# A change to a kernel

A Trainium2 kernel in raw Bass. Each change is traced through the code before it is run; then its result is given, and at the end why.

## The inputs

From the reference program:

~~~python
kernel_name = 'mk_adj_preln_d2_adj_r2_87eb56'
_drawn_inputs = setup_inputs
def setup_inputs(seed: int=0):
    np.random.seed(seed)
    _w = jnp.asarray
    def _rec_inputs():
        import jax
        import jax.numpy as jnp
        _gk = jax.random.key(seed)
        x = -9.806e-05 + 1 * jax.random.normal(jax.random.fold_in(_gk, 1), (4096, 64), jnp.float32)
        _a = jax.random.bernoulli(jax.random.fold_in(_gk, 2), 0.000488281, (4096, 4096))
        adj = _a.astype(jnp.int32)
        return (x, adj)
    x, adj = _rec_inputs()
    def _L0_gnn_setup():
        import jax, jax.numpy as jnp
        import numpy as np
        ALPHA = 0.2
        NEG_BIG = -9000000000000000.0
        key = jax.random.key(seed)
        k1, k2, k3, k4, k5 = jax.random.split(key, 5)
        N, M, F_in, F_out = (4096, 4096, 64, 64)
        item_embs = jax.random.normal(k1, (N, F_in), dtype=jnp.float32)
        entity_embs = jax.random.normal(k2, (M, F_in), dtype=jnp.float32)
        adj = jax.random.randint(k3, (N, M), 0, 2, dtype=jnp.int32)
        W = jax.random.normal(k4, (F_in, F_out), dtype=jnp.float32)
        a = jax.random.normal(k5, (2 * F_out, 1), dtype=jnp.float32)
        return {'item_embs': item_embs, 'entity_embs': entity_embs, 'adj': adj, 'W': W, 'a': a}
    _L0_gnn_all = _L0_gnn_setup()
    _L0_gnn_in = {k: v for k, v in _L0_gnn_all.items() if k in ('entity_embs', 'W', 'a')}
    del _L0_gnn_all
    def _L1_gnn_setup():
        import jax, jax.numpy as jnp
        import numpy as np
        ALPHA = 0.2
        NEG_INF = -9000000000000000.0
        key = jax.random.key(seed)
        k1, k2, k3, k4 = jax.random.split(key, 4)
        N, F_IN, F_OUT = (512, 64, 64)
        h = jax.random.normal(k1, (N, F_IN), dtype=jnp.float32)
        adj = jax.random.randint(k2, (N, N), 0, 2, dtype=jnp.int32)
        lim_W = 1.414 * np.sqrt(6.0 / (F_IN + F_OUT))
        W = jax.random.uniform(k3, (F_IN, F_OUT), minval=-lim_W, maxval=lim_W, dtype=jnp.float32)
        lim_a = 1.414 * np.sqrt(6.0 / (2 * F_OUT + 1))
        a = jax.random.uniform(k4, (2 * F_OUT, 1), minval=-lim_a, maxval=lim_a, dtype=jnp.float32)
        return {'h': h, 'adj': adj, 'W': W, 'a': a}
    _L1_gnn_all = _L1_gnn_setup()
    _L1_gnn_in = {k: v for k, v in _L1_gnn_all.items() if k in ('W', 'a')}
    del _L1_gnn_all
    return {'x': x, 'adj': adj, 'L0_gnn_entity_embs': _L0_gnn_in['entity_embs'], 'L0_gnn_W': _L0_gnn_in['W'], 'L0_gnn_a': _L0_gnn_in['a'], 'L1_gnn_W': _L1_gnn_in['W'], 'L1_gnn_a': _L1_gnn_in['a']}
def setup_inputs(seed=0):
    import zlib
    import numpy as np
    out = dict(_drawn_inputs(seed))
    spreads = {}
    factors = {}
    for name, (base, spread) in spreads.items():
        noise = np.random.default_rng([zlib.crc32(name.encode()), seed]).standard_normal(out[name].shape)
        drawn = base * np.exp(spread * noise) if base else spread * noise
        out[name] = jnp.asarray(drawn.astype(out[name].dtype))
    for name, factor in factors.items():
        out[name] = (out[name] * factor).astype(out[name].dtype)
    return out
~~~

## The kernel

This version passes the check below. Parts that the changes do not touch are left out, as marked.

~~~python
import concourse.bass as bass
from concourse import mybir
from contextlib import ExitStack
N = 4096
F = 64
P = 128
TILES = N // P
GT = 4
GROUPS = TILES // GT
ROWS = 13
CODES = -(-P // ROWS)
POS = CODES * P
POSBITS = 11
VALID = float(1 << POSBITS)
SEG = 64
NSEG = POS // SEG
TOP = 24
CH = 3
ENTRIES = CH * P
NCH = CH * GT
VF = F + 2
# ... lines 22 to 24 left out
SLOPE = 0.2
UP = 1 / SLOPE - 1
EPS = 1e-5
NEWTON = 3
def const_columns():
    at, where = 0, {}
    for name, width in (("ident", P), ("code", CODES), ("before", P), ("tile", GT), ("block", 1),
                        ("slot", ENTRIES), ("entry", CH), ("top", TOP), ("group", CODES), ("bit", ROWS)):
# ... lines 33 to 35 left out
def graph_attention(nc, x, adj, ent, W0, a0, W1, a1, consts, places, tab0, tab1, out):
# ... lines 37 to 41 left out
    X = mybir.AxisListType.X
# ... lines 43 to 49 left out
    with ctx:
        def sb(name, shape, dt=fp32):
            return ctx.enter_context(nc.sbuf_tensor(name, shape, dt))
        def ps(name, shape):
            return ctx.enter_context(nc.psum_tensor(name, shape, fp32))
        def sem(name):
            return ctx.enter_context(nc.semaphore(name))
        cst = sb("cst", [P, width])
        ident = cst[:, where["ident"][0]:where["ident"][1]]
# ... lines 59 to 64 left out
        before = sb("before", [P, P], bf16)
# ... lines 66 to 68 left out
        ones = sb("ones", [P, P])
# ... lines 70 to 76 left out
        wbc = sb("wbc", [P, 2, F])
        part = sb("part", [P, VF])
        xs = sb("xs", [P, TILES, F])
        h0 = sb("h0", [P, TILES, F])
        x1 = xs
        V = [sb("V0", [P, TILES, VF]), sb("V1", [P, TILES, VF])]
        s = [sb("s0", [P, TILES]), sb("s1", [P, TILES])]
        sumV = [sb("sumV0", [P, VF]), sb("sumV1", [P, VF])]
# ... lines 85 to 91 left out
        over = sb("over", [P, 4])
# ... lines 93 to 96 left out
        end = sb("end", [P, 1])
        R = sb("R", [P, ENTRIES])
# ... lines 99 to 104 left out
        code = sb("code", [P, NCH], i32)
        biti = sb("biti", [P, NCH, ROWS], i32)
# ... lines 107 to 113 stand in the diff
        Vrows1 = A[:, 0:2, :].rearrange("p k n -> p (k n)").bitcast(fp32)[:, 0:GROUPS * NCH * VF].rearrange(
            "p (q c v) -> p q c v", q=GROUPS, c=NCH)
        Vg = [sb("Vga", [P, NCH, VF]), sb("Vgb", [P, NCH, VF])]
        wT = sb("wT", [P, NCH, P])
        scores = sb("scores", [P, GT, ENTRIES])
        weights = sb("weights", [P, GT, ENTRIES])
        PT = sb("PT", [P, NCH, P])
        Mx = sb("Mx", [P, GT])
        nguard = sb("nguard", [P, GT])
        empty = sb("empty", [P, 2, GT])
        att = sb("att", [P, GT, VF])
        rden = sb("rden", [P, GT])
        hp = sb("hp", [P, GT, F])
# ... lines 127 to 133 stand in the diff
        nmean = sb("nmean", [P, GT])
        masked = sb("masked", [P, 1])
# ... lines 136 to 153 stand in the diff
        adj_in = [sem(f"adj_in{k}") for k in range(GT)]
        edges_ready = sem("edges_ready")
# ... lines 156 to 164 left out
        idx_ready = sem("idx_ready")
# ... lines 166 to 168 left out
        sum_ready = sem("sum_ready")
        sum_copied = sem("sum_copied")
        tab_out = sem("tab_out")
        mean_ready = sem("mean_ready")
        h1_ready = sem("h1_ready")
        h1t_ready = sem("h1t_ready")
        h1t_copied = sem("h1t_copied")
        wh_ready = sem("wh_ready")
        v1_copied = sem("v1_copied")
# ... lines 178 to 183 stand in the diff
        pen_ready = sem("pen_ready")
        out_ready = sem("out_ready")
        stored = [sem("stored0"), sem("stored1")]
        over_ready = sem("over_ready")
        overT_ready = sem("overT_ready")
        flag_ready = sem("flag_ready")
# ... lines 190 to 192 left out
        wt_ready, wps_ready, relu_done, leaky_done, guard_ready = (
            pair("wt_ready"), pair("wps_ready"), pair("relu_done"), pair("leaky_done"), pair("guard_ready"))
        exps_done, pps_ready, pt_ready, nv_done = pair("exps_done"), pair("pps_ready"), pair("pt_ready"), pair("nv_done")
        neg_ready, elu_done = pair("neg_ready"), pair("elu_done")
# ... lines 197 to 203 stand in the diff
        def linker(eng, semaphore, q=0, per=0):
            n = [0]
            def link(ins):
                n[0] += 1
                ins.then_inc(semaphore, 1)
                eng.wait_ge(semaphore, q * per + n[0])
            def check():
                assert not per or n[0] == per, (n[0], per)
            link.check = check
            return link
        def bc(ap, axis, n):
            v = ap.unsqueeze(axis)
            shape = list(v.shape)
            shape[axis] = n
            return v.broadcast_to(shape)
# ... lines 219 to 226 left out
        def positive(eng, semaphore, value):
            if not isinstance(value, int) or value > 0:
                eng.wait_ge(semaphore, value)
        def rolled(eng, first, last, body, peel, looped=GROUPS):
# ... lines 231 to 239 left out
            for v in range(mid + 2 * pairs, last):
                body(v, v % 2)
        def rows1(q):
            if isinstance(q, int):
# ... lines 244 to 252 stand in the diff
        def _(sp):
            sp.dma_start(cst[:, :], consts[:, :]).then_inc(in_small, 16)
# ... lines 255 to 261 left out
            sp.dma_start(V[0][:, :, 0:F], ent_v).then_inc(in_ent, 16)
            for k in range(GT):
                sp.dma_start(A[:, k, :], adj[k * P:(k + 1) * P, :]).then_inc(adj_in[k], 16)
                if k == 0:
                    sp.dma_start(xs[:, :, :], x_v).then_inc(in_x, 16)
            with sp.Fori(1, GROUPS) as q:
# ... lines 268 to 279 stand in the diff
                    out=rows[:, c, :], out_offset=None, in_=tab[L][:, :],
                    in_offset=bass.IndirectOffsetOnAxis(ap=idx_all[:, q * NCH + c:q * NCH + c + 1], axis=0),
                ).then_inc(rows_in[L][q % 2], 16)
        @block.gpsimd
        def _(pool):
            nc.gpsimd.memset(ones[:, :], 1.0).then_inc(ready, 1)
            nc.gpsimd.memset(ones2[:, :], 1.0).then_inc(ready, 1)
            nc.gpsimd.memset(V[0][:, :, F + 1:VF], 1.0).then_inc(ready, 1)
# ... lines 288 to 311 stand in the diff
                gather(1, q, rows1(q))
        def pe_scores(pe, L, q):
            pe.wait_ge(wt_ready[L], q + 1)
# ... lines 315 to 330 stand in the diff
            last.then_inc(nv_done[L], 1)
        @block.tensor
        def _(pe):
# ... lines 334 to 336 left out
            nc.tensor.transpose(sums[0:F, F:2 * F], W1e[:, 0:F], ident[0:F, 0:F]).then_inc(pe_pre, 1)
            pe.wait_ge(dve_pre, 1)
            for c in range(2):
                nc.tensor.matmul(sums[:, 128 + c * F:128 + (c + 1) * F], a0b[:, c, :], W0T[:, :], start=True, stop=True)
# ... lines 341 to 347 stand in the diff
                for b in range(TILES):
                    last = nc.tensor.matmul(low[:, k % 2, b * CODES:(b + 1) * CODES],
                                            edges[:, k % 2, b * P:(b + 1) * P], code_w[:, :], start=True, stop=True)
                last.then_inc(codes_done, 1)
            def offsets(q):
                pe.wait_ge(cnt_ready, q + 1)
                nc.tensor.matmul(offs, before[:, :], cntb[:, :], start=True, stop=True).then_inc(offs_ready, 1)
            def entry_list(q):
                pe.wait_ge(expand_ready, q + 1)
                for c in range(CH):
                    last = nc.tensor.matmul(entp[:, c, :, :], R[:, c * P:(c + 1) * P], Xbd[:, :, :],
                                            start=True, stop=True)
# ... lines 360 to 367 stand in the diff
                    m = min(4, CODES - g0)
                    positive(pe, keys_copied, q * 3 + n)
                    nc.tensor.matmul(kbank[:, 0:m * P], ones2[:, :], place_w[:, g0 * P:(g0 + m) * P],
                                     start=True, stop=False)
                    for g in range(m):
                        last = nc.tensor.matmul(kbank[:, g * P:(g + 1) * P],
                                                codes[:, g0 + g, :, :].rearrange("p a b -> p (a b)"), ident,
                                                start=False, stop=(g == m - 1))
                    last.then_inc(keyps_ready, 1)
            def hidden_t(q):
                pe.wait_ge(h1_ready, q + 1)
                alone(pe)
                for t in range(GT):
                    last = nc.tensor.transpose(sums[0:F, t * P:(t + 1) * P], h1[:, t, :], ident)
                last.then_inc(h1t_ready, 1)
            def hidden_w(q):
                pe.wait_ge(h1t_copied, q + 1)
                pe.wait_ge(keys_copied, min(3 * (q + LAG_H), 3 * GROUPS) if isinstance(q, int) else 3 * (q + LAG_H))
                for t in range(GT):
# ... lines 387 to 420 stand in the diff
                    positive(pe, leaky_done[1], v)
                    pe_scores(pe, 1, v)
                if isinstance(v, int) and v == 0:
                    value_sums(2)
                if has(v, 1):
                    pe_probs(pe, 1, v - 1)
# ... lines 427 to 451 stand in the diff
                                     accum_out=sums_of[:, t:t + 1])
                last = nc.scalar.activation(h1[:, t, :], src[:, t, :], ACT.Relu, bias=nmean[:, t:t + 1])
            last.then_inc(h1_ready, 1)
        def act_elu(act, L, q):
            act.wait_ge(neg_ready[L], q + 1)
            nc.scalar.activation(en[:, :, :], neg[:, :, :], ACT.Exp).then_inc(elu_done[L], 1)
        @block.scalar
        def _(act):
            act.wait_ge(row_done, 1)
            act.dma_start(tab_v[0], V[0][:, :, :]).then_inc(tab_out, 16)
            def copy_codes(q, k):
                act.wait_ge(codes_done, q * GT + k + 1)
                if k == 0:
                    positive(act, keyps_ready, q * 3)
                nc.scalar.copy(codes[:, :, k, :],
                               low[:, k % 2, 0:TILES * CODES].rearrange("p (b c) -> p c b", c=CODES)
                               ).then_inc(codes_copied, 1)
            def copy_keys(q):
                for n, g0 in enumerate(range(0, CODES, 4)):
# ... lines 471 to 474 left out
                    nc.scalar.copy(keys[:, g0 * P:(g0 + m) * P], kbank[:, 0:m * P]).then_inc(keys_copied, 1)
            def act_center(q):
                act.wait_ge(mean_ready, q + 1)
                center(at(x1, q), at(ssq, q), GT)
            def copy_hidden(q):
                act.wait_ge(h1t_ready, q + 1)
                nc.scalar.copy(h1T[:, :, :], sums[0:F, :].rearrange("p (t r) -> p t r", t=GT)).then_inc(h1t_copied, 1)
            def copy_values(q):
                act.wait_ge(wh_ready, q + 1)
                nc.scalar.copy(at3(V[1], q, 0, F + 1), whp[:, :, 0:F + 1])
                nc.scalar.copy(at(s[1], q), whp[:, :, F + 1]).then_inc(v1_copied, 1)
            def penalties(q):
                act.wait_ge(mask_ready, q + 1)
                dst = pen[:, q, :, :] if isinstance(q, int) else pen[:, bass.ds(q, 1), :, :].rearrange(
# ... lines 489 to 523 stand in the diff
                    act_probs(act, 1, v - 1)
                if has(v, 0):
                    act_relu(act, 1, v)
# ... lines 527 to 533 stand in the diff
                    act.wait_ge(out_ready, q + 1)
                    dst = out_v[:, q * GT:(q + 1) * GT, :] if isinstance(q, int) else out_v[:, bass.ds(q * GT, GT), :]
                    act.dma_start(dst, outs[1 - k][:, :, :]).then_inc(stored[1 - k], 16)
# ... lines 537 to 556 stand in the diff
            nc.vector.tensor_scalar(empty[:, k, 0:n], Mx[:, 0:n], FLOOR, None, ALU.is_lt)
            return nc.vector.tensor_scalar(nguard[:, 0:n], Mx[:, 0:n], FLOOR, -SLOPE, ALU.max, ALU.mult)
        def dve_masked(dve, L, q, k, rows):
            if L == 0:
                dve.wait_ge(pen_ready, q + 1)
            dve.wait_ge(rows_in[L][k], (q - k + 2) * (NCH * 8))
            pq = pen[:, q, :, 0:P] if isinstance(q, int) else pen[:, bass.ds(q, 1), :, 0:P].rearrange("p a b c -> p (a b) c")
# ... lines 564 to 571 stand in the diff
            row_guards(k, GT).then_inc(guard_ready[L], 1)
            link.check()
        def attended(link, L, q, k, n, npsAP, tiles):
            link(nc.vector.tensor_tensor(att[:, 0:n, :], bc(sumV[L][:, :], 1, n),
# ... lines 576 to 578 left out
            last = nc.vector.tensor_tensor(hp[:, 0:n, :], att[:, 0:n, 0:F], bc(rden[:, 0:n], 2, F), ALU.mult)
# ... lines 580 to 583 left out
        def dve_attended(dve, L, q, k):
            link = linker(dve, link_t4a[L], q, LINKS_T4A + (L == 0))
            dve.wait_ge(nv_done[L], q + 1)
# ... lines 587 to 606 left out
        def _(dve):
# ... lines 608 to 612 left out
            nc.vector.tensor_copy(before[:, :], cst[:, where["before"][0]:where["before"][1]])
# ... lines 614 to 619 left out
            nc.vector.tensor_copy(W1T[:, :], sums[0:F, F:2 * F]).then_inc(dve_pre, 1)
# ... lines 621 to 623 left out
            nc.vector.tensor_scalar(wbc[:, 0, :], sums[:, 128:192], UP, None, ALU.mult)
            nc.vector.tensor_copy(wbc[:, 1, :], sums[:, 192:256]).then_inc(dve_pre, 1)
            dve.wait_ge(dve_pre, 2)
# ... lines 627 to 656 stand in the diff
                alone(dve)
                for n in range(NSEG):
                    last = nc.vector.max(slots[:, n, :], keys[:, n * SEG:(n + 1) * SEG])
                last.then_inc(keys_used, 1)
# ... lines 661 to 676 left out
            def expand(q):
# ... lines 678 to 685 left out
                nc.vector.scalar_tensor_tensor(R[:, :], slot_no, end[:, 0:1], R0[:, :],
                                               ALU.is_lt, ALU.mult).then_inc(expand_ready, 1)
                link.check()
            def decode(q):
                link = linker(dve, link_b3, q, LINKS_B3)
                dve.wait_ge(entries_ready, q + 1)
                d3 = dist[:, :].rearrange("p (c g) -> p c g", c=CH)
                link(nc.vector.tensor_tensor(d3, bc(entry_no, 2, GT), entp[:, :, :, TOP], ALU.subtract))
                link(nc.vector.tensor_tensor(hit[:, :, :], bc(top_no, 1, NCH), bc(dist[:, :], 2, TOP), ALU.is_equal))
                e3 = entp.rearrange("p c g k -> p (c g) k")
                link(nc.vector.tensor_tensor(hit[:, :, :], hit[:, :, :], e3[:, :, 0:TOP], ALU.mult))
                link(nc.vector.reduce_sum(dist[:, :], hit[:, :, :], X))
                link(nc.vector.tensor_copy(keyi[:, :], dist[:, :]))
                nc.vector.tensor_scalar(grp[:, :], keyi[:, :], 7, 15, ALU.logical_shift_right, ALU.bitwise_and)
                nc.vector.tensor_scalar(col[:, :], keyi[:, :], 127, None, ALU.bitwise_and)
                link(nc.vector.tensor_scalar(code[:, :], keyi[:, :], POSBITS, None, ALU.logical_shift_right))
                link(nc.vector.tensor_tensor(biti[:, :, :], bc(code[:, :], 2, ROWS), bc(bit_w[:, :], 1, NCH),
# ... lines 703 to 754 stand in the diff
                        dve_masked(dve, 1, 0, 0, rows1(0))
                    dve_guards(dve, 1, v, k)
                    if isinstance(v, int) and v == 0:
# ... lines 758 to 761 left out
                if has(v, 1):
                    if isinstance(v, int) and v == 1:
                        dve.wait_ge(sum_copied, 2)
# ... lines 765 to 780 left out
        g_link = {n: sem("g_link_" + n) for n in ("a0", "a1", "b0", "b1", "c0", "c1", "sc")}
# ... lines 782 to 794 left out
        def _(sp):
# ... lines 796 to 805 left out
        def _(pe):
            def program():
                for L in range(2):
# ... lines 809 to 827 left out
                    def values(t, u):
                        pe.wait_ge(g["turned_copied"], (L * TILES + t) * UNITS + (u + 1))
                        for b in range(4):
                            last = nc.tensor.matmul(nps[:, 0, :], PT[:, 4 * (u % 2) + b, :], V[L][:, 4 * u + b, :],
# ... lines 832 to 849 left out
        def _(act):
            def program():
                for L in range(2):
# ... lines 853 to 860 left out
                    def tile(t):
# ... lines 862 to 875 left out
                        if L == 0:
# ... lines 877 to 879 left out
                            nc.scalar.copy(h1T[:, 0, :], sums[0:F, P:2 * P]).then_inc(g["h1t_copied"], 1)
                            act.wait_ge(g["wh_ready"], t + 1)
                            nc.scalar.copy(one3(V[1], t, 0, F + 1), whp[:, 0:1, 0:F + 1])
                            nc.scalar.copy(one(s[1], t), whp[:, 0, F + 1:F + 2]).then_inc(g["v1_copied"], 1)
                        else:
                            act.wait_ge(g["out_ready"], t + 1)
                            act.dma_start(out[bass.ds(t * P, P), :], outs[0][:, 0, :]).then_inc(g["stored"], 16)
# ... lines 887 to 890 left out
        def _(dve):
            def program():
                dve.wait_ge(g["x_in"], 16)
# ... lines 894 to 901 stand in the diff
                    def spread(t):
                        if L or not isinstance(t, int):
                            dve.wait_ge(g["spread_copied"], L * TILES + t)
                        nc.vector.tensor_scalar(diag, ident, one3(V[L], t, F, F + 1).rearrange("p a b -> p (a b)"),
                                                None, ALU.mult).then_inc(g["diag_ready"], 1)
                    each_tile(dve, spread, 1)
                    dve.wait_ge(g["spread_copied"], (L + 1) * TILES)
                    def tile(t):
# ... lines 910 to 914 left out
                        nc.vector.tensor_tensor(score, score, trow, ALU.add).then_inc(g["sums_done"], 1)
                        dve.wait_ge(g["relu_done"], L * TILES + t + 1)
                        nc.vector.tensor_tensor(ex2, ex2, score, ALU.add).then_inc(g["leaky_done"], 1)
# ... lines 918 to 967 left out
def kernel(**inputs):
# ... lines 969 to 974 left out
    def add(name, a):
        arrays[name] = a
        args.append(nc.dram_tensor(name, a.shape, _mybir.dt.from_np(a.dtype), kind="ExternalInput").ap())
# ... lines 978 to 982 left out
    for n in range(2):
        args.append(nc.dram_tensor(f"value_table{n}", (N, VF), _mybir.dt.float32, kind="Internal").ap())
    for i, (shape, dtype) in enumerate(_OUTS):
        dt = _mybir.dt.from_np(_np.dtype(dtype))
        args.append(nc.dram_tensor(f"out_{i}_dram", shape, dt, kind="ExternalOutput").ap())
# ... lines 988 to 990 left out
~~~

## The check

Each version is built for the chip and then run in the instruction-level simulator with its race detector on. The run must end, and the outputs must be finite and agree with the reference within bounds. A version can fail by a data race, a semaphore race, a deadlock, NaN or inf, wrong values, a read of memory that it has not written, or a refusal by the build. The simulator fills memory that was never written with NaN and refuses most reads of bytes that still belong to an earlier tile.

## Change 1, to the kernel above

~~~diff
--- before.py
+++ after.py
@@ -107,7 +107,6 @@
         bitb = sb("bitb", [P, NCH, ROWS], bf16)
         grpb = sb("grpb", [P, NCH, CODES], bf16)
         mask = sb("mask", [P, NCH, MROWS], bf16)
-        R0 = mask[:, :, :].rearrange("p n m -> p (n m)").bitcast(fp32)[:, 0:ENTRIES]
         pen = sb("pen", [P, GROUPS, NCH, MROWS], bf16)
         idx_all = sb("idx_all", [P, GROUPS * NCH], i32)
         flag = sb("flag", [1, 1], i32)
@@ -127,7 +126,9 @@
         neg = sb("neg", [P, GT, F])
         en = sb("en", [P, GT, F])
         y = sb("y", [P, GT, F])
-        outs = [sb("outa", [P, GT, F]), sb("outb", [P, GT, F])]
+        out_tiles = sb("out_tiles", [P, 2, GT, F])
+        outs = [out_tiles[:, 0], out_tiles[:, 1]]
+        R0 = out_tiles[:, :, :, :].rearrange("p k t f -> p (k t f)")[:, 0:ENTRIES]
         h1 = sb("h1", [P, GT, F])
         h1T = sb("h1T", [F, GT, P])
         mean = sb("mean", [P, GT])
@@ -136,18 +137,20 @@
         ssq = sb("ssq", [P, TILES])
         rstd = sb("rstd", [P, 3, TILES])
         big = pen[:, :, :, :].rearrange("p a b c -> p (a b c)").bitcast(fp32)
-        lnc0 = big[:, 0:TILES * F].rearrange("p (t f) -> p t f", f=F)
-        lnq0 = big[:, TILES * F:2 * TILES * F].rearrange("p (t f) -> p t f", f=F)
+        product = big[:, 0:TILES * F].rearrange("p (t f) -> p t f", f=F)
+        squares = big[:, TILES * F:2 * TILES * F].rearrange("p (t f) -> p t f", f=F)
         low = ps("low", [P, 3, 512])
         sums = ps("sums", [P, 512])
         work = ps("work", [P, 3, 512])
         kbank = ps("kbank", [P, 512])
         offs = low[:, 2, 400:401]
         entp = low[:, 2, 0:NCH * (TOP + 2)].rearrange("p (c g k) -> p c g k", c=CH, g=GT)
+        flags_row = low[0:1, 2, 384:512]
         nps = sums[:, 0:GT * VF].rearrange("p (t f) -> p t f", t=GT)
+        column_sums = sums[:, GT * VF:(GT + 1) * VF]
         whp = kbank[:, 0:GT * VF].rearrange("p (t f) -> p t f", t=GT)
         wps = work[:, :, :].rearrange("p a b -> p (a b)").rearrange("p (t e) -> p t e", t=GT)
-        pps = [work, low]
+        pps = [wps, low[:, :, :].rearrange("p a b -> p (a b)").rearrange("p (t e) -> p t e", t=GT)]
         in_small = sem("in_small")
         in_x = sem("in_x")
         in_ent = sem("in_ent")
@@ -178,6 +181,10 @@
         v1_scaled = sem("v1_scaled")
         row_done = sem("row_done")
         pool_pre = sem("pool_pre")
+        mean0_ready = sem("mean0_ready")
+        relu0_done = sem("relu0_done")
+        root_ready = sem("root_ready")
+        hidden_ready = sem("hidden_ready")
         part_ready = sem("part_ready")
         bits_ready = sem("bits_ready")
         mask_ready = sem("mask_ready")
@@ -197,7 +204,7 @@
         link_pre, link_b1, link_b2, link_b3 = sem("link_pre"), sem("link_b1"), sem("link_b2"), sem("link_b3")
         link_t2, link_t4a, link_t4b = pair("link_t2"), pair("link_t4a"), pair("link_t4b")
         link_end = sem("link_end")
-        link_sc = sem("link_sc")
+        link_root = sem("link_root")
         passed = sem("passed")
         def alone(eng):
             eng.sem_inc(passed, 1)
@@ -244,9 +251,14 @@
                 return Vrows1[:, q, :, :]
             return Vrows1[:, bass.ds(q, 1), :, :].rearrange("p a c v -> p (a c) v")
         LAG_B, LAG_T, LAG_R, LAG_H = 1, 2, 3, 4
-        STEPS = GROUPS + LAG_H
+        STEPS = GROUPS + LAG_R
+        TABLE_PIECES = [(0, GROUPS - 2), (GROUPS - 2, GROUPS - 1), (GROUPS - 1, GROUPS)]
         def has(v, lag):
-            return not isinstance(v, int) or 0 <= v - lag < GROUPS
+            return (not isinstance(v, int) or 0 <= v - lag < GROUPS) and not (lag == LAG_H and past(v, 1))
+        def past(v, more=0):
+            return isinstance(v, int) and v >= GROUPS + more
+        def by_vector(L, q):
+            return L == 1 or past(q, -2)
         block_ctx = ExitStack()
         block = block_ctx.enter_context(nc.Block())
         @block.sync
@@ -268,12 +280,12 @@
                 for k in range(GT):
                     sp.wait_ge(edges_ready, q * GT + (k + 1 - GT))
                     sp.dma_start(A[:, k, :], adj[bass.ds(q * (GT * P) + k * P, P), :]).then_inc(adj_in[k], 16)
-            for n, (q0, q1) in enumerate([(0, GROUPS - LAG_H + 1)] + [(q, q + 1) for q in range(GROUPS - LAG_H + 1, GROUPS)]):
+            for n, (q0, q1) in enumerate(TABLE_PIECES):
                 sp.wait_ge(v1_scaled, n + 1)
                 sp.dma_start(tab_v[1][:, q0 * GT:q1 * GT, :], V[1][:, q0 * GT:q1 * GT, :]).then_inc(tab_out, 16)
         def leaky(eng, ops, L, q):
             eng.wait_ge(relu_done[L], q + 1)
-            ops.tensor_tensor(scores[:, :, :], weights[:, :, :] if L == 0 else wps, scores[:, :, :], ALU.add).then_inc(leaky_done[L], 1)
+            ops.tensor_tensor(scores[:, :, :], wps if by_vector(L, q) else weights[:, :, :], scores[:, :, :], ALU.add).then_inc(leaky_done[L], 1)
         def gather(L, q, rows):
             for c in range(NCH):
                 nc.gpsimd.indirect_dma_start(
@@ -288,24 +300,32 @@
             nc.gpsimd.memset(V[1][:, :, F + 1:VF], 1.0).then_inc(ready, 1)
             pool.wait_ge(dve_pre, 2)
             pool.wait_ge(in_ent, 16)
-            nc.gpsimd.tensor_tensor(lnq0, V[0][:, :, 0:F], bc(wbc[:, 1, :], 1, TILES), ALU.mult).then_inc(pool_pre, 1)
+            nc.gpsimd.tensor_tensor(product, V[0][:, :, 0:F], bc(wbc[:, 1, :], 1, TILES), ALU.mult).then_inc(pool_pre, 1)
+            pool.wait_ge(row_done, 1)
+            pool.wait_ge(relu0_done, 1)
+            nc.gpsimd.tensor_tensor(product, h0[:, :, :], bc(wbc[:, 0, :], 1, TILES), ALU.mult).then_inc(pool_pre, 1)
             def masks(q):
-                pool.wait_ge(idx_ready, q + 1)
                 pool.wait_ge(bits_ready, q + 1)
+                if q >= 1:
+                    pool.wait_ge(pen_ready, q)
                 m4 = mask[:, :, :].rearrange("p n (c r) -> p n c r", c=CODES)
                 nc.gpsimd.tensor_tensor(m4, bc(grpb[:, :, :], 3, ROWS), bc(bitb[:, :, :], 2, CODES),
                                         ALU.mult).then_inc(mask_ready, 1)
             pool.wait_ge(tab_out, 16)
-            for v in range(LAG_B, GROUPS + LAG_T):
-                if has(v, LAG_T):
-                    leaky(pool, nc.gpsimd, 0, v - LAG_T)
-                if has(v, LAG_B):
-                    q = v - LAG_B
+            for q in range(GROUPS):
+                if q >= 1 and not by_vector(0, q - 1):
+                    leaky(pool, nc.gpsimd, 0, q - 1)
+                pool.wait_ge(idx_ready, q + 1)
+                if q >= 2:
+                    pool.wait_ge(nv_done[0], q - 1)
+                gather(0, q, Vg[q % 2])
+                if q < GROUPS - 1:
                     masks(q)
-                    if q >= 2:
-                        pool.wait_ge(nv_done[0], q - 1)
-                    gather(0, q, Vg[q % 2])
-            pool.wait_ge(tab_out, 16 * (1 + LAG_H))
+                if q == 0:
+                    pool.wait_ge(root_ready, 1)
+                    nc.gpsimd.tensor_tensor(h0[:, :, :], h0[:, :, :], bc(rstd[:, 0, :], 2, F), ALU.mult
+                                            ).then_inc(hidden_ready, 1)
+            pool.wait_ge(tab_out, 16 * (1 + len(TABLE_PIECES)))
             for q in range(GROUPS):
                 if q >= 2:
                     pool.wait_ge(rows_in[1][q % 2], (q // 2) * NCH * 16)
@@ -315,16 +335,16 @@
             for t in range(GT):
                 for c in range(CH):
                     last = nc.tensor.transpose(wps[:, t, c * P:(c + 1) * P], wT[:, c * GT + t, :], ident)
-            last.then_inc(wps_ready[L], 1)
+                last.then_inc(wps_ready[L], 1)
         def pe_probs(pe, L, q):
-            pe.wait_ge(exps_done[L], q + 1)
             for t in range(GT):
+                pe.wait_ge(exps_done[L], q * GT + (t + 1))
                 for c in range(CH):
-                    last = nc.tensor.transpose(pps[L][:, c, t * P:(t + 1) * P], weights[:, t, c * P:(c + 1) * P], ident)
-            last.then_inc(pps_ready[L], 1)
+                    last = nc.tensor.transpose(pps[L][:, t, c * P:(c + 1) * P], weights[:, t, c * P:(c + 1) * P], ident)
+                last.then_inc(pps_ready[L], 1)
         def pe_values(pe, L, q, rows):
-            pe.wait_ge(pt_ready[L], q + 1)
             for t in range(GT):
+                pe.wait_ge(pt_ready[L], q * GT + (t + 1))
                 for c in range(CH):
                     last = nc.tensor.matmul(nps[:, t, :], PT[:, c * GT + t, :], rows[:, c * GT + t, :],
                                             start=(c == 0), stop=(c == CH - 1))
@@ -341,7 +361,7 @@
             nc.tensor.matmul(sums[0:F, 256:258], W1T[:, :], a1s[:, :], start=True, stop=True).then_inc(pe_pre, 1)
             def value_sums(n):
                 pe.wait_ge(part_ready, n)
-                nc.tensor.matmul(kbank[:, 0:VF], ones[:, :], part[:, :], start=True, stop=True).then_inc(sum_ready, 1)
+                nc.tensor.matmul(column_sums, ones[:, :], part[:, :], start=True, stop=True).then_inc(sum_ready, 1)
             def tile_codes(q, k):
                 pe.wait_ge(edges_ready, q * GT + k + 1)
                 positive(pe, codes_copied, q * GT + (k + 1 - 2))
@@ -360,8 +380,6 @@
                 last.then_inc(entries_ready, 1)
             def key_pieces(q):
                 pe.wait_ge(codes_copied, (q + 1) * GT)
-                if isinstance(q, int) and q == 0:
-                    pe.wait_ge(sum_copied, 1)
                 if not isinstance(q, int) or q >= LAG_H:
                     pe.wait_ge(v1_copied, q - (LAG_H - 1))
                 for n, g0 in enumerate(range(0, CODES, 4)):
@@ -387,34 +405,38 @@
                     last = nc.tensor.matmul(whp[:, t, :], h1T[:, t, :], W1e[:, :], start=True, stop=True)
                 last.then_inc(wh_ready, 1)
             def step(v, k):
-                if has(v, LAG_R):
-                    pe_probs(pe, 0, v - LAG_R)
                 if has(v, 0):
                     tile_codes(v, 0)
                 if has(v, LAG_H):
                     hidden_t(v - LAG_H)
                 if has(v, 0):
                     tile_codes(v, 1)
-                if isinstance(v, int) and v == 0:
+                if isinstance(v, int) and v == 1:
                     value_sums(1)
                 if has(v, LAG_H):
                     hidden_w(v - LAG_H)
+                if isinstance(v, int) and v == GROUPS + 1:
+                    pe.wait_ge(over_ready, 1)
+                    nc.tensor.matmul(flags_row, over[:, 1:2], ident, start=True, stop=True).then_inc(overT_ready, 1)
+                if has(v, LAG_R):
+                    pe_probs(pe, 0, v - LAG_R)
+                if has(v, LAG_B):
+                    offsets(v - LAG_B)
                 if has(v, LAG_R):
                     pe_values(pe, 0, v - LAG_R, Vg[1 - k])
+                if has(v, 0):
+                    tile_codes(v, 2)
                 if has(v, LAG_B):
-                    offsets(v - LAG_B)
-                if has(v, 0):
-                    tile_codes(v, 2)
+                    entry_list(v - LAG_B)
                 if has(v, LAG_T):
                     pe_scores(pe, 0, v - LAG_T)
-                if has(v, LAG_B):
-                    entry_list(v - LAG_B)
                 if has(v, 0):
                     tile_codes(v, 3)
                     key_pieces(v)
+                if past(v):
+                    hidden_t(v - LAG_R)
+                    hidden_w(v - LAG_R)
             rolled(pe, 0, STEPS, step, 4)
-            pe.wait_ge(over_ready, 1)
-            nc.tensor.matmul(sums[0:1, 384:512], over[:, 1:2], ident, start=True, stop=True).then_inc(overT_ready, 1)
             pe.wait_ge(flag_ready, 1)
             def step1(v, k):
                 if has(v, 0):
@@ -427,25 +449,27 @@
                     pe_values(pe, 1, v - 1, rows1(v - 1))
             rolled(pe, 0, GROUPS + 1, step1, 2)
         def act_relu(act, L, q):
-            act.wait_ge(wps_ready[L], q + 1)
-            if L == 0:
+            if not by_vector(L, q):
+                act.wait_ge(wps_ready[L], (q + 1) * GT)
                 nc.scalar.copy(weights[:, :, :], wps)
             for t in range(GT):
+                if by_vector(L, q):
+                    act.wait_ge(wps_ready[L], q * GT + (t + 1))
                 own = s[L][:, q * GT + t:q * GT + t + 1] if isinstance(q, int) else s[L][:, bass.ds(q * GT + t, 1)]
                 last = nc.scalar.activation(scores[:, t, :], wps[:, t, :], ACT.Relu, bias=own, scale=UP)
             last.then_inc(relu_done[L], 1)
         def act_exps(act, L, q):
             act.wait_ge(guard_ready[L], q + 1)
             for t in range(GT):
-                last = nc.scalar.activation(weights[:, t, :], scores[:, t, :], ACT.Exp, bias=nguard[:, t:t + 1], scale=SLOPE)
-            last.then_inc(exps_done[L], 1)
+                nc.scalar.activation(weights[:, t, :], scores[:, t, :], ACT.Exp, bias=nguard[:, t:t + 1], scale=SLOPE
+                                     ).then_inc(exps_done[L], 1)
         def act_probs(act, L, q):
-            act.wait_ge(pps_ready[L], q + 1)
             positive(act, nv_done[L], q)
-            for c in range(CH):
-                last = nc.scalar.copy(PT[:, c * GT:(c + 1) * GT, :],
-                                      pps[L][:, c, :].rearrange("p (t r) -> p t r", t=GT))
-            last.then_inc(pt_ready[L], 1)
+            by_tile = PT[:, :, :].rearrange("p (c t) r -> p t c r", t=GT)
+            for t in range(GT):
+                act.wait_ge(pps_ready[L], q * GT + (t + 1))
+                nc.scalar.copy(by_tile[:, t, :, :], pps[L][:, t, :].rearrange("p (c r) -> p c r", c=CH)
+                               ).then_inc(pt_ready[L], 1)
         def center(src, sums_of, n):
             for t in range(n):
                 nc.scalar.activation(y[:, t, :], src[:, t, :], ACT.Square, bias=nmean[:, t:t + 1],
@@ -489,35 +513,55 @@
                     "p a b c -> p (a b) c")
                 nc.scalar.activation(dst, mask[:, :, :], ACT.Identity, bias=masked[:, :], scale=BIG
                                      ).then_inc(pen_ready, 1)
+            def hidden_tiles(t0, t1):
+                act.wait_ge(mean0_ready, 1)
+                for t in range(t0, t1):
+                    own = rstd[:, 2, t:t + 1]
+                    nc.scalar.activation(squares[:, t, :], xs[:, t, :], ACT.Square, bias=own, accum_out=ssq[:, t:t + 1])
+                    last = nc.scalar.activation(h0[:, t, :], xs[:, t, :], ACT.Relu, bias=own)
+                if t1 == TILES:
+                    last.then_inc(relu0_done, 1)
+            def hidden(q):
+                act_center(q)
+                copy_hidden(q)
+                copy_values(q)
             def step(v, k):
+                if has(v, LAG_H):
+                    act_center(v - LAG_H)
+                if has(v, 0):
+                    copy_codes(v, 0)
+                if has(v, LAG_T):
+                    penalties(v - LAG_T)
+                if has(v, LAG_H):
+                    copy_hidden(v - LAG_H)
+                if has(v, 0):
+                    copy_codes(v, 1)
+                if isinstance(v, int) and v == 0:
+                    hidden_tiles(0, 10)
+                if isinstance(v, int) and v == 1:
+                    act.wait_ge(sum_ready, 1)
+                    nc.scalar.copy(sumV[0][:, :], column_sums).then_inc(sum_copied, 1)
+                if has(v, LAG_H):
+                    copy_values(v - LAG_H)
                 if has(v, LAG_R):
                     act_exps(act, 0, v - LAG_R)
-                if has(v, LAG_H):
-                    act_center(v - LAG_H)
-                if has(v, LAG_T):
-                    penalties(v - LAG_T)
-                if has(v, LAG_R):
                     act_probs(act, 0, v - LAG_R)
                 if has(v, 0):
-                    copy_codes(v, 0)
-                if has(v, LAG_H):
-                    copy_hidden(v - LAG_H)
-                if has(v, 0):
-                    copy_codes(v, 1)
+                    copy_codes(v, 2)
                 if isinstance(v, int) and v == 0:
-                    act.wait_ge(sum_ready, 1)
-                    nc.scalar.copy(sumV[0][:, :], kbank[:, 0:VF]).then_inc(sum_copied, 1)
-                if has(v, LAG_H):
-                    copy_values(v - LAG_H)
-                if has(v, 0):
-                    copy_codes(v, 2)
+                    hidden_tiles(10, 20)
+                if has(v, LAG_R) and not past(v):
+                    act_elu(act, 0, v - LAG_R)
                 if has(v, LAG_T):
                     act_relu(act, 0, v - LAG_T)
-                if has(v, LAG_R):
-                    act_elu(act, 0, v - LAG_R)
                 if has(v, 0):
                     copy_codes(v, 3)
                     copy_keys(v)
+                if isinstance(v, int) and v == 0:
+                    hidden_tiles(20, TILES)
+                if past(v):
+                    act_elu(act, 0, v - LAG_R)
+                    hidden(v - LAG_R)
             rolled(act, 0, STEPS, step, 4)
             def step1(v, k):
                 if has(v, 1):
@@ -527,7 +571,7 @@
                     act_exps(act, 1, v)
                 if isinstance(v, int) and v == 0:
                     act.wait_ge(sum_ready, 2)
-                    nc.scalar.copy(sumV[1][:, :], kbank[:, 0:VF]).then_inc(sum_copied, 1)
+                    nc.scalar.copy(sumV[1][:, :], column_sums).then_inc(sum_copied, 1)
                 if has(v, 1):
                     act_elu(act, 1, v - 1)
                     q = v - 1
@@ -537,20 +581,22 @@
             rolled(act, 0, GROUPS + 1, step1, 2)
             for k in range(2):
                 act.wait_ge(stored[k], 16 * (GROUPS // 2))
-        LINKS_SC = 3 + 3 * NEWTON
+        LINKS_ROOT = 2 + 3 * NEWTON
         LINKS_B1, LINKS_B2, LINKS_B3, LINKS_T4A, LINKS_T4B = 10, 3, 8, 4, (3, 1)
         def inverse_root(link, ss, r, v, g):
             link(nc.vector.tensor_scalar(v, ss, 1.0 / F, EPS, ALU.mult, ALU.add))
             ri = r.bitcast(i32)
             link(nc.vector.tensor_scalar(ri, v.bitcast(i32), 1, None, ALU.logical_shift_right))
             link(nc.vector.tensor_scalar(ri, ri, -1.0, float(0x5F3759DF), ALU.mult, ALU.add))
-            for _ in range(NEWTON):
+            for n in range(NEWTON):
                 link(nc.vector.tensor_tensor(g, r, r, ALU.mult))
                 link(nc.vector.scalar_tensor_tensor(g, g, -0.5, v, ALU.mult, ALU.mult))
-                link(nc.vector.scalar_tensor_tensor(r, g, 1.5, r, ALU.add, ALU.mult))
-        def scale_values(link, V1t, s1t, ss, n):
-            r, v, g = (rstd[:, i, 0:n] for i in range(3))
-            inverse_root(link, ss, r, v, g)
+                last = nc.vector.scalar_tensor_tensor(r, g, 1.5, r, ALU.add, ALU.mult)
+                if n == NEWTON - 1:
+                    return last
+                link(last)
+        def scale_values(V1t, s1t, n):
+            r = rstd[:, 0, 0:n]
             nc.vector.tensor_tensor(s1t, s1t, r, ALU.mult)
             return nc.vector.tensor_tensor(V1t, V1t, bc(r, 2, F + 1), ALU.mult)
         def row_guards(k, n):
@@ -564,8 +610,8 @@
             nc.vector.tensor_tensor(wT[:, :, :], pq, rows[:, :, F:F + 1].broadcast_to([P, NCH, P]),
                                     ALU.add).then_inc(wt_ready[L], 1)
         def dve_guards(dve, L, q, k):
-            if L == 1:
-                leaky(dve, nc.vector, 1, q)
+            if by_vector(L, q):
+                leaky(dve, nc.vector, L, q)
             link = linker(dve, link_t2[L], q, 1)
             dve.wait_ge(leaky_done[L], q + 1)
             link(nc.vector.reduce_max(Mx[:, :], scores[:, :, :], X))
@@ -627,30 +673,30 @@
             r, v, g = (rstd[:, i, :] for i in range(3))
             def table_scores():
                 dve.wait_ge(pool_pre, 1)
-                nc.vector.reduce_sum(V[0][:, :, F], lnq0, X).then_inc(row_done, 1)
+                nc.vector.reduce_sum(V[0][:, :, F], product, X).then_inc(row_done, 1)
+            def hidden_means():
+                dve.wait_ge(in_x, 16)
+                link(nc.vector.reduce_sum(v, xs[:, :, :], X))
+                nc.vector.tensor_scalar(g, v, -1.0 / F, None, ALU.mult).then_inc(mean0_ready, 1)
+            def value_part():
                 dve.wait_ge(row_done, 1)
                 nc.vector.reduce_sum(part[:, :], V[0][:, :, :].rearrange("p t f -> p f t"), X).then_inc(part_ready, 1)
-            def hidden_mean():
-                dve.wait_ge(in_x, 16)
-                link(nc.vector.reduce_sum(v, xs[:, :, :], X))
-                link(nc.vector.tensor_scalar(g, v, -1.0 / F, None, ALU.mult))
-                link(nc.vector.tensor_tensor(lnc0, xs[:, :, :], bc(g, 2, F), ALU.add))
-            def hidden_root():
-                link(nc.vector.tensor_tensor(h0[:, :, :], lnc0, lnc0, ALU.mult))
-                link(nc.vector.reduce_sum(ssq[:, :], h0[:, :, :], X))
-                inverse_root(link, ssq[:, :], r, v, g)
+            def hidden_roots():
+                dve.wait_ge(relu0_done, 1)
+                inverse_root(link, ssq[:, :], r, v, g).then_inc(root_ready, 1)
             def hidden_scores():
-                link(nc.vector.tensor_scalar(lnc0, lnc0, 0.0, None, ALU.max))
-                link(nc.vector.tensor_tensor(h0[:, :, :], lnc0, bc(r, 2, F), ALU.mult))
-                link(nc.vector.tensor_tensor(lnc0, h0[:, :, :], bc(wbc[:, 0, :], 1, TILES), ALU.mult))
-                link(nc.vector.reduce_sum(s[0][:, :], lnc0, X))
-            first_steps = {0: table_scores, 1: hidden_mean, 2: hidden_root, 3: hidden_scores}
+                dve.wait_ge(pool_pre, 2)
+                link(nc.vector.reduce_sum(s[0][:, :], product, X))
+                dve.wait_ge(root_ready, 1)
+                link(nc.vector.tensor_tensor(s[0][:, :], s[0][:, :], r, ALU.mult))
+            first_steps = {(0, 0): table_scores, (0, 1): hidden_means, (0, 3): value_part,
+                           (1, 2): hidden_roots, (1, 3): hidden_scores}
             def tile_edges(q, k):
                 dve.wait_ge(adj_in[k], (q + 1) * 16)
                 positive(dve, codes_done, q * GT + (k + 1 - 2))
                 nc.vector.tensor_scalar(edges[:, k % 2, :], A[:, k, :], 0.0, None, ALU.is_gt).then_inc(edges_ready, 1)
-                if isinstance(q, int) and q == 0 and k in first_steps:
-                    first_steps[k]()
+                if isinstance(q, int) and (q, k) in first_steps:
+                    first_steps[q, k]()
             def best_keys(q):
                 link = linker(dve, link_b1, q, LINKS_B1)
                 dve.wait_ge(keys_copied, q * 3 + 3)
@@ -703,52 +749,71 @@
                                              ALU.bitwise_and))
                 nc.vector.scalar_tensor_tensor(at(idx_all, q, NCH), e3[:, :, TOP + 1], float(P), col[:, :],
                                                ALU.mult, ALU.add).then_inc(idx_ready, 1)
-                positive(dve, pen_ready, q)
+                positive(dve, mask_ready, q)
                 link(nc.vector.tensor_scalar(bitb[:, :, :], biti[:, :, :], 0.0, None, ALU.is_gt))
                 nc.vector.tensor_tensor(grpb[:, :, :], bc(group_no, 1, NCH), bc(grp[:, :], 2, CODES),
                                         ALU.is_equal).then_inc(bits_ready, 1)
                 link.check()
+            def last_masks():
+                dve.wait_ge(bits_ready, GROUPS)
+                dve.wait_ge(pen_ready, GROUPS - 1)
+                m4 = mask[:, :, :].rearrange("p n (c r) -> p n c r", c=CODES)
+                nc.vector.tensor_tensor(m4, bc(grpb[:, :, :], 3, ROWS), bc(bitb[:, :, :], 2, CODES),
+                                        ALU.mult).then_inc(mask_ready, 1)
+            def roots(n, q0, q1):
+                link = linker(dve, link_root, n, LINKS_ROOT + 1)
+                dve.wait_ge(h1_ready, q1)
+                w = (q1 - q0) * GT
+                link(inverse_root(link, ssq[:, q0 * GT:q1 * GT], rstd[:, 0, 0:w], rstd[:, 1, 0:w], rstd[:, 2, 0:w]))
+                link.check()
+            def scaled(q0, q1):
+                dve.wait_ge(v1_copied, q1)
+                t0, t1 = q0 * GT, q1 * GT
+                scale_values(V[1][:, t0:t1, 0:F + 1], s[1][:, t0:t1], t1 - t0).then_inc(v1_scaled, 1)
             def step(v, k):
                 if has(v, 0):
                     tile_edges(v, 0)
                     tile_edges(v, 1)
+                if has(v, LAG_R):
+                    dve_guards(dve, 0, v - LAG_R, 1 - k)
                 if has(v, LAG_B):
                     best_keys(v - LAG_B)
                 if has(v, 0):
                     tile_edges(v, 2)
-                if has(v, LAG_T):
-                    dve_masked(dve, 0, v - LAG_T, k, Vg[k])
                 if has(v, LAG_B):
                     expand(v - LAG_B)
-                if isinstance(v, int) and v == LAG_R:
-                    dve.wait_ge(sum_copied, 1)
+                if past(v):
+                    if has(v, LAG_B):
+                        decode(v - LAG_B)
+                        last_masks()
+                        nc.vector.tensor_copy(over[:, 1:2], over[:, 0:1]).then_inc(over_ready, 1)
+                    if v == GROUPS + 1:
+                        link = linker(dve, link_end)
+                        dve.wait_ge(overT_ready, 1)
+                        link(nc.vector.reduce_max(end[0:1, :], flags_row, X))
+                        nc.vector.tensor_scalar(flag[:, :], end[0:1, :], VALID, None, ALU.is_ge).then_inc(flag_ready, 1)
+                    if v > GROUPS:
+                        n = v - GROUPS - 1
+                        roots(n, *TABLE_PIECES[n])
+                        scaled(*TABLE_PIECES[n])
+                    if has(v, LAG_T):
+                        dve_masked(dve, 0, v - LAG_T, k, Vg[k])
                 if has(v, LAG_R):
+                    if isinstance(v, int) and v == LAG_R:
+                        dve.wait_ge(sum_copied, 1)
+                        dve.wait_ge(hidden_ready, 1)
                     dve_attended(dve, 0, v - LAG_R, 1 - k)
+                if has(v, LAG_T) and not past(v):
+                    dve_masked(dve, 0, v - LAG_T, k, Vg[k])
                 if has(v, 0):
                     tile_edges(v, 3)
-                if has(v, LAG_B):
-                    decode(v - LAG_B)
-                if has(v, LAG_T):
-                    dve_guards(dve, 0, v - LAG_T, k)
                 if has(v, LAG_R):
                     dve_rows(dve, 0, v - LAG_R, 1 - k)
-                if isinstance(v, int) and v >= GROUPS:
-                    scaled(0 if v == GROUPS else v - LAG_H, v - LAG_H + 1)
-            def scaled(q0, q1):
-                link = linker(dve, link_sc, len(scale_links), LINKS_SC)
-                scale_links.append(q1)
-                dve.wait_ge(v1_copied, q1)
-                t0, t1 = q0 * GT, q1 * GT
-                scale_values(link, V[1][:, t0:t1, 0:F + 1], s[1][:, t0:t1], ssq[:, t0:t1], t1 - t0
-                             ).then_inc(v1_scaled, 1)
-                link.check()
-            scale_links = []
+                if has(v, LAG_B) and not past(v):
+                    decode(v - LAG_B)
             rolled(dve, 0, STEPS, step, 4)
-            nc.vector.tensor_copy(over[:, 1:2], over[:, 0:1]).then_inc(over_ready, 1)
-            link = linker(dve, link_end)
-            dve.wait_ge(overT_ready, 1)
-            link(nc.vector.reduce_max(end[0:1, :], sums[0:1, 384:512], X))
-            nc.vector.tensor_scalar(flag[:, :], end[0:1, :], VALID, None, ALU.is_ge).then_inc(flag_ready, 1)
+            roots(2, *TABLE_PIECES[2])
+            scaled(*TABLE_PIECES[2])
             def step1(v, k):
                 if has(v, 0):
                     if isinstance(v, int) and v == 0:
@@ -894,8 +959,9 @@
                 for L in range(2):
                     if L:
                         dve.wait_ge(g["v1_copied"], TILES)
-                        scale_values(linker(dve, g_link["sc"]), V[1][:, :, 0:F + 1], s[1][:, :], ssq[:, :], TILES
-                                     ).then_inc(g["v1_scaled"], 1)
+                        link = linker(dve, g_link["sc"])
+                        link(inverse_root(link, ssq[:, :], *(rstd[:, i, :] for i in range(3))))
+                        scale_values(V[1][:, :, 0:F + 1], s[1][:, :], TILES).then_inc(g["v1_scaled"], 1)
                         dve.wait_ge(g["v1_scaled"], 1)
                         nc.vector.reduce_sum(part[:, :], V[1][:, :, :].rearrange("p t f -> p f t"), X
                                              ).then_inc(g["part_ready"], 1)
~~~

### Trace

1. Hunks in order.
- R0 moves from `mask` to the new `out_tiles` [P,2,4,64].
- lnc0/lnq0 become `product`/`squares` over `pen`. `column_sums` is sums[:,264:330] and `flags_row` is low bank 2. `pps` becomes two [P,4,384] views.
- New semaphores are mean0_ready, relu0_done, root_ready, hidden_ready and link_root. STEPS is 11 and TABLE_PIECES has 3 parts.
- Leaky moves to Vector for layer 1 and for layer 0 groups 6 and 7. Pool is reordered to leaky(q-1), gather(q), masks(q), and it scales h0.
- wps_ready, exps_done, pps_ready and pt_ready now count tiles.
- The PE, ACT and DVE steps are reordered, with a new tail for v=8..10. Root and scale are split.

2. R0 needs 384 fp32 and `out_tiles` holds 512 per partition. `outs` is stored only in layer 1, after the last `expand(7)` at v=8, and `flag_ready` follows that on DVE. The writer of R0 is in left-out lines. The printed reuse is clean.

3. Does `product` fit, and is it free in time? CODES=10, so if MROWS is 130, pen is 8*12*130*2 = 24960 B, or 6240 fp32. `squares` ends at 4096. Pool's second product waits `row_done` and `relu0_done`. Penalties(0) overwrites words 0..779 after mask_ready 1, which needs bits_ready 1 from decode(0). Decode(0) stands after `hidden_scores` in DVE's v=1, whose reduction of `product` is linked. This closes.

4. Startup waits. DVE (0,1) posts mean0_ready after in_x. ACT runs tiles 0..9, 10..19 and 20..31 and posts relu0_done once. DVE reaches its relu0_done wait at (1,2), and nothing ACT needs in v=0 comes later than that. `inverse_root` overwrites rstd[:,2], the bias, only after relu0_done. Pool scales h0 after root_ready, and DVE waits `hidden_ready` at v=3 before attended(0). s[0] is multiplied by r after the linked reduction, and scaling after ReLU is valid because r is positive.

5. `column_sums` shares the bank of nps. At v=1 nps has not been written, and hidden_t(0) comes at v=4, after the ACT copy through the h1_ready chain. In layer 1, ACT copies it in v=0, before act_probs(1,0) posts the pt_ready that PE waits for before writing nps. This is ordered.

6. Pool order. q=1 waits relu_done 1 (ACT v=2), which needs gather(0), masks(0) and masked(0), all issued without Pool's q=1. decode(1) waits mask_ready 1. At q=2, relu_done 2 comes from v=3, decode(2) waits mask_ready 2 and nv_done 1 comes from PE v=3. At q=6 Pool runs leaky(5). At q=7 by_vector(0,6) skips it, and DVE does 6 and 7 at v=9 and v=10. Counts 1..8 are all supplied.

7. Tail. At v=8, hidden(4) runs by LAG_H and hidden(5) by past. v=9 does 6 and v=10 does 7; `has(9, LAG_H)` is false because of past(v,1). DVE at v=8 runs guards(5), best_keys(7), expand(7), decode(7) with mask_ready 7, last_masks with pen_ready 7, masked(6), attended(5) and rows(5). ACT's penalties(6) precedes act_relu(6), which needs masked(6), and masked(6) stands before attended(5), so there is no cycle. At v=9, roots(0) waits h1_ready 6 and scaled(0,6) waits v1_copied 6, both supplied at the end of v=8. The final piece waits 8.

8. Link count in roots: 3 + (3+3+2) = 11 inside, plus the outer link = 12 = LINKS_ROOT+1. The three calls use bases 0, 12 and 24. This agrees.

9. Is whp overwritten early at v=8? hidden_w(5) waits h1t_copied 6, and ACT issues copy_values(4) before copy_hidden(5). ScalarE is a strict FIFO, so the earlier read is done first. h1T is reused after wh_ready 5 was waited on.

10. Now the tile-level handshakes. Layer 1 scores: PE runs `transpose(wps[:, t, c * P:(c + 1) * P], ...)` and, per t, `last.then_inc(wps_ready[L], 1)`. ACT waits q*4+t+1 and reads wps[:,t,:]. wps is 384 columns per tile over three 512-column banks:
- t=0: 0..383, bank 0
- t=1: 384..767, banks 0 and 1
- t=2: 768..1151, banks 1 and 2
- t=3: 1152..1535, bank 2

At q=0, wps_ready 1 lets ACT read columns 0..383 of bank 0. PE has no wait before its next instruction, the transpose for t=1, c=0, which writes 384..511 of the same bank on all quadrants. The bytes are disjoint but the bank is the same.

11. Does anything order the two? PE's only wait in pe_scores is `wt_ready[L]` before the loops, and relu_done is posted after all four tiles. No line closes it. The Trainium skill's PSUM page states that a TensorE write and a ScalarE read in one bank × quadrant collide even at disjoint columns, that colliding reads return wrong data, and that guarding goes by bank, not address. Before, one increment after all twelve transposes kept ACT out.

12. The same happens in probabilities. PE waits only exps_done per tile, writes pps[L][:,t,:] and increments. ACT starts its copy of tile 0 when pps_ready reaches q*4+1. By then exps_done may already stand at q*4+4, because ACT issues all four Exps before `act_probs`, so PE proceeds to columns 384..511 of bank 0 while ACT reads 0..383. This holds for both layers (banks of `work` for layer 0, `low` for layer 1), first at v=3. Layer 0 act_relu for groups 0..5 still waits (q+1)*4 and is clean; groups 6 and 7 are not.

13. PE pe_values per tile reads PT[:, c*4+t] after pt_ready q*4+t+1 and writes nps in `sums`, while ACT reads `work` or `low`. The banks differ and by_tile[:,t] covers exactly those PT slots. This is clean.

14. Weighing. Steps 2 to 9 and 13 show no cycle, no missing count and no wrong formula. Steps 10 to 12 show PE writes and ACT reads in one bank with nothing between them, met first in act_probs for layer 0, group 0. Whether the detector holds unordered accesses to a bank with disjoint bytes to be a conflict decides the result. If it does, the forecast is a PSUM bank conflict; if it goes by bytes, the version should pass.

Verdict before the run: it fails with a data race (chance of passing: 46 in 100).

### Result

The version failed with a data race.

~~~text
PsumBankConflict: PSUM bank conflict (core 0): Activation READ(work) and the earlier PE WRITE(work) both use PSUM bank 4, partitions 0-31, and nothing orders them: the earlier instruction is PE instruction #517 and engine Activation is only synchronized with PE instructions through #516.
Prior Instruction I-1329 :  PE Matmult wait:S[exps_done_l0]>=2 out=[dt.float32@work_set+384:[[1536, 128], [1, 128]]] in=[dt.float32@cst_set:[[705, 128], [1, 128]], dt.float32@weights_set+384:[[1536, 128], [1, 128]]] start_tensor_calc=True stop_tensor_calc=True is_transpose=True tile_size=(128, 128) tile_position=(0, 0) 
Current Instruction I-2654 : ACT TensorCopy wait:S[pps_ready_l0]>=1 out=[dt.float32@PT_set:[[1536, 128], [512, 3], [1, 128]]] in=[dt.float32@work_set:[[1536, 128], [1, 384]]]  update:S[pt_ready_l0]++1
~~~

## Trying a fix

Step 12 found it. The message's prior instruction is PE #517, the tile 1 transpose at `work_set+384` after `exps_done_l0` 2; the current one is ACT's 384-column read after `pps_ready_l0` 1, which covers PE only through #516. Both use bank 4. Step 10 names the same slip in `act_relu`.

~~~diff
--- before.py
+++ after.py
@@ -455,5 +455,5 @@
             for t in range(GT):
                 if by_vector(L, q):
-                    act.wait_ge(wps_ready[L], q * GT + (t + 1))
+                    act.wait_ge(wps_ready[L], q * GT + min(t + 2, GT))
                 own = s[L][:, q * GT + t:q * GT + t + 1] if isinstance(q, int) else s[L][:, bass.ds(q * GT + t, 1)]
                 last = nc.scalar.activation(scores[:, t, :], wps[:, t, :], ACT.Relu, bias=own, scale=UP)
@@ -468,5 +468,5 @@
             by_tile = PT[:, :, :].rearrange("p (c t) r -> p t c r", t=GT)
             for t in range(GT):
-                act.wait_ge(pps_ready[L], q * GT + (t + 1))
+                act.wait_ge(pps_ready[L], q * GT + min(t + 2, GT))
                 nc.scalar.copy(by_tile[:, t, :, :], pps[L][:, t, :].rearrange("p (c r) -> p c r", c=CH)
                                ).then_inc(pt_ready[L], 1)
~~~

ACT now reads tile 0 after PE tile 1, tile 1 after PE tile 2, and tiles 2 and 3 after PE tile 3. PE's remaining writes then lie in banks that the current read does not touch. PE's transposes need nothing from these ACT reads, and four increments per group still arrive, so no cycle or missing count appears. The per-tile handoff stays. The main risk is another fault of the large reordering that this early stop hid, perhaps in left-out lines. Chance of passing: 77 in 100.

The patched version passed the check.

The run confirms both new waits together on this check; the patched version was not run on a chip. The patch cures the fault: each ACT read starts after PE has left its banks. It gives up a little overlap: tile 0's read also waits for tile 1's columns 512..767, in another bank. The `act_relu` hunk was not tested alone. The printed code shows no further place to mend.

## Why change 1 failed

The deciding rule is on the PSUM page of the Trainium skill and in the message: a TensorE write and a ScalarE read need ordering per bank and quadrant, not per byte. Before the change, one increment after all twelve transposes protected these lines.

A chip would be harmed if the accesses overlap: it raises `PSUM_COLLISION` and colliding reads mostly return wrong data, even at disjoint columns. This pair on a chip is not run.

The trace in hindsight. Steps 10 to 12 decided it, and step 12 named the reported pair. One statement in step 1 is false: leaky does not move to Vector for layer 1, because `dve_guards` already ran it there under `if L == 1:` before the change. Only layer 0 groups 6 and 7 move. The verdict does not rest on it. The result settles step 14's open doubt: the detector goes by bank, although the bytes are disjoint. The second place, `act_relu` in layer 1 and in groups 6 and 7 of layer 0, has the same slip by the code, but the run stopped before it. The patched version mends both places and keeps increments per tile. Steps 2 and 3 rest partly on left-out lines: the writer of `R0` and the value of `MROWS`.

To carry over. When a handshake between TensorE and a PSUM reader is split into smaller pieces, lay the pieces over the 512-column fp32 banks. A piece of 384 columns lets the next write enter the bank that is being read.
